# A change to a kernel

A Trainium2 kernel in raw Bass. Each change is traced through the code before it is run; then its result is given, and at the end why.

## The inputs

From the reference program:

~~~python
kernel_name = 'mk_recurrent_d1_jaxref_r8_f075e5'
~~~

The reference program's inputs, by name, type and shape:

~~~text
L0_attn_x: float32 [2, 1024, 128]
L0_attn_W_in: float32 [384, 128]
L0_attn_conv_w: float32 [192, 4]
L0_attn_conv_b: float32 [192]
L0_attn_W_gates: float32 [384, 192]
L0_attn_b_gates: float32 [384]
L0_attn_forget_base: float32 [192]
L0_attn_W_out: float32 [128, 192]
L0_ffn_Wqkv: float32 [6, 128, 3072]
L0_ffn_q_scale: float32 [6, 64]
L0_ffn_k_scale: float32 [6, 64]
L0_ffn_Wo: float32 [6, 1024, 128]
L0_ffn_ln_g: float32 [6, 128]
L0_ffn_ln_b: float32 [6, 128]
L0_ffn_W1: float32 [6, 128, 682]
L0_ffn_b1: float32 [6, 682]
L0_ffn_W2: float32 [6, 341, 128]
L0_ffn_b2: float32 [6, 128]
~~~

## The kernel

This version passes the check below. Parts that the changes do not touch are left out, as marked.

~~~python
import math
from contextlib import ExitStack
from dataclasses import dataclass
import numpy as np
import concourse.bass as bass
from concourse import mybir
F32 = mybir.dt.float32
I32 = mybir.dt.int32
F32R = mybir.dt.float32r
BF16 = mybir.dt.bfloat16
ALU = mybir.AluOpType
ACT = mybir.ActivationFunctionType
AX = mybir.AxisListType
P = 128
B, SEQ, DIM = 2, 1024, 128
TILES = SEQ // P
HIDDEN, CONV_K = 192, 4
HID_LO, HID_HI = P, HIDDEN - P
DEPTH, HEADS, DH, WINDOW = 6, 16, 64, 32
INNER = HEADS * DH
# ... lines 21 to 25 left out
LN_EPS = 1e-5
NORM_FLOOR_SQ = 1e-24
STEPS = DEPTH * TILES
# ... lines 29 to 34 stand in the diff
class Step:
    l: object
    t: int
    @property
    def fixed(self):
        return isinstance(self.l, int)
    @property
    def n(self):
        return self.l * TILES + self.t
    @property
    def tile(self):
        return self.t % TILES
    @property
    def layer(self):
        return self.l + self.t // TILES
    @property
    def first(self):
        return self.fixed and self.n == 0
    @property
    def past_first_layer(self):
        return not self.fixed or self.n >= TILES
    @property
    def last_layer(self):
        return self.fixed and self.l == DEPTH - 1
    def __add__(self, k):
        return Step(self.l, self.t + k)
    def __sub__(self, k):
# ... lines 62 to 87 stand in the diff
    for b in range(B):
# ... lines 89 to 93 left out
def pv_order(i):
    order = []
# ... lines 96 to 101 left out
def fill(order, i, what):
    if i.fixed:
        n = sum(len(order(Step(0, k))) for k in range(i.n)) + order(i).index(what)
        return n % 2, n // 2 + 1
    full = order(i)
    n = sum(len(order(Step(0, k))) for k in range(LOOP)) + full.index(what)
    return n % 2, i.l * (TILES * len(full) // 2) + (i.t - LOOP) * (len(full) // 2) + n // 2 + 1
def exists(order, i, what):
    return not i.fixed or (i.n >= 0 and what in order(i))
def build(nc, a):
    with ExitStack() as ctx:
        def sb(name, shape, dt=F32):
            return ctx.enter_context(nc.sbuf_tensor(name, shape, dt))
        def sem(name):
            return ctx.enter_context(nc.semaphore(name))
        x = sb("x", [P, B, 1 + SEQ])
        xmid = sb("xmid", [P, B, 1 + SEQ])
        branch = sb("branch", [P, B, SEQ])
        ident = sb("ident", [P, P])
# ... lines 121 to 128 stand in the diff
@dataclass(frozen=True)
# ... lines 130 to 137 stand in the diff
        def sb(name, shape, dt=F32):
            return ctx.enter_context(nc.sbuf_tensor(name, shape, dt))
        def sem(name):
            return ctx.enter_context(nc.semaphore(name))
# ... lines 142 to 152 left out
        s_set = sem("r_set")
# ... lines 154 to 158 left out
        with nc.Block() as block:
            @block.sync
            def _(sp):
                xin = a["x"].rearrange("b (t p) d -> p (b t) d", p=P)
                for q in range(X_PARTS):
                    sp.dma_start(xt(q * PART, PART).rearrange('p (t d) -> p t d', d=DIM), xin[:, q * PART:(q + 1) * PART, :]).then_inc(s_x[q], 16)
# ... lines 165 to 167 left out
                w.load_first(sp)
# ... lines 169 to 175 stand in the diff
                for part in range(3):
                    w.split_high(nc.gpsimd.tensor_copy, pool, 0, part)
                    w.split_low(nc.gpsimd, pool, 0, part)
            @block.vector
            def _(dve):
# ... lines 181 to 196 left out
                v.tensor_tensor(rstd[:, :], rstd[:, :], nw[:, :], ALU.mult).then_inc(s_nw, 1)
                dve.wait_ge(s_nw, 4)
                for t in range(NT):
                    v.tensor_scalar(xt(t), xt(t), mv[:, t, 0:1], rstd[:, t:t + 1],
                                    ALU.subtract, ALU.mult).then_inc(s_xn, 1)
                dve.wait_ge(s_const, 16)
                v.tensor_scalar(w.centre_w[:, :], ident[:, :], -1.0 / DIM, None, ALU.add).then_inc(w.centre_ready, 1)
            @block.scalar
# ... lines 205 to 211 stand in the diff
                for t in range(0, NT, 4):
                    act.wait_ge(s_tr, t // 4 + 1)
                    s.activation(x[:, t // TILES, 1 + (t % TILES) * P:1 + (t % TILES + 4) * P], ps[:, t // 4, :],
                                 ACT.Copy).then_inc(s_xT, 1)
                act.wait_ge(s_xT, NT // 4)
            @block.tensor
            def _(pe):
# ... lines 219 to 226 left out
def layer_tiles(nc, ctx, a, xmid):
    def sb(name, shape, dt=F32):
        return ctx.enter_context(nc.sbuf_tensor(name, shape, dt))
    def sem(name):
# ... lines 231 to 236 left out
    w.qk = per_stream("qk", [P, 2 * INNER])
# ... lines 238 to 256 left out
    w.wqkv_in, w.hi_ready, w.lo_ready = [[sem(f"w{n}_{what}") for n in "qkv"] for what in ("loaded", "high", "low")]
# ... lines 258 to 287 left out
        for part in range(3):
# ... lines 289 to 309 left out
def layers(nc, a, x, xmid, branch, ident, w, rec):
    with ExitStack() as ctx:
        def sb(name, shape, dt=F32):
            return ctx.enter_context(nc.sbuf_tensor(name, shape, dt))
# ... lines 314 to 323 left out
        qk = w.qk
        xsh = per_stream("xsh", [P, P])
        xs_hi, xs_lo = ([sb(f"xs_{n}{b}", [P, P], F32R) for b in range(B)] for n in ("hi", "lo"))
        sq = sb("sq", [P, 2 * INNER])
        ss, rinv = (per_stream(n, [P, 2 * HEADS + B]) for n in ("ss", "rinv"))
        newt, floored, lnv = (sb(n, [P, 2 * HEADS + B]) for n in ("newt", "floored", "log_ss"))
        t2 = sb("t2", [P, 2 * INNER])
        qkr = per_stream("qkr", [P, 2 * INNER])
        v_new = per_stream("v_new", [P, INNER])
# ... lines 333 to 337 left out
        ps_qn = [ctx.enter_context(nc.psum_tensor(f"ps_qn{i}", [P, COLS], F32)) for i in range(2)]
        ps_tr = [ctx.enter_context(nc.psum_tensor(f"ps_tr{i}", [P, COLS], F32)) for i in range(2)]
        ps_s = ctx.enter_context(nc.psum_tensor("ps_s", [P, HP, 2, 2 * WINDOW], F32))
# ... lines 341 to 362 stand in the diff
        VAR = P + B * P
        consts, cleared, centre_ready, lo_ready, wo_in, gb_in, w1_in, w2_in, b2_in = (
            w.consts, w.cleared, w.centre_ready, w.lo_ready, w.wo_in, w.gb_in, w.w1_in, w.w2_in, w.b2_in)
        qn_full, qn_done = [[sem(f"qn_{n}{i}") for i in range(2)] for n in ("filled", "evacuated")]
        tr_full, tr_done = [[sem(f"tr_{n}{i}") for i in range(2)] for n in ("filled", "evacuated")]
        pv_full, pv_done = [[sem(f"pv_{n}{i}") for i in range(2)] for n in ("filled", "evacuated")]
        def streams(name):
            return [sem(f"{name}{b}") for b in range(B)]
        tab_ready, mask_in, mask_ready, fx_in = sem("tab_ready"), sem("mask_loaded"), sem("mask_ready"), sem("fx_shifted")
        x_shifted, xs_high, xs_ready = map(streams, ("x_shifted", "xs_high", "xs_ready"))
        squared, ss_sum, newton, logged, rooted, added, qk_ready = map(streams, (
            "squared", "ss_sum", "newton", "logged", "rooted", "added", "qk_ready"))
        v_carried, v_moved, k_carried = map(streams, ("v_carried", "v_moved", "k_carried"))
        s_full, s_read = sem("scores_filled"), sem("scores_read")
        max_ready, exp_ready, sum_ready, rec_ready, probs_ready = map(streams, (
            "max_ready", "exp_ready", "sum_ready", "rec_ready", "probs_ready"))
# ... lines 379 to 387 stand in the diff
        def after_first(eng, semaphore, value, step):
            if not step.first:
                eng.wait_ge(semaphore, value)
        def wait_fill(eng, sems, order, i, what):
            if exists(order, i, what):
                bank, n = fill(order, i, what)
                eng.wait_ge(sems[bank], n)
# ... lines 395 to 413 left out
        with nc.Block() as block:
            @block.sync
            def _(sp):
# ... lines 417 to 479 left out
                def load_recurrent(i, b):
                    if (i.n, b) == (1, 0):
# ... lines 482 to 494 stand in the diff
                    if b == 0:
# ... lines 496 to 506 left out
            def _(pe):
                mm, tr = nc.tensor.matmul, nc.tensor.transpose
                def flat(t):
                    return t[:, :, :].rearrange("p b t -> p (b t)")
                def next_bank(i, what):
                    bank, n = fill(qn_order, i, what)
                    ring_free(pe, qn_done, bank, n)
                    return bank
# ... lines 515 to 641 left out
                def ffn_up(i, c):
# ... lines 643 to 649 left out
                    bank = next_bank(i, ("up", c))
# ... lines 651 to 702 stand in the diff
                    probs_v(i, b, 1)
                    qkv(i, b, (2,))
# ... lines 705 to 713 left out
                    else:
# ... lines 715 to 718 left out
                        transpose_qk(i, b, 0)
# ... lines 720 to 729 stand in the diff
                steps(pe, half)
            @block.scalar
            def _(act):
# ... lines 733 to 828 left out
                def ffn_gelu(i, c):
# ... lines 830 to 833 left out
                    act.wait_ge(qn_full[bank], k)
                    if c == 0 and not m.first:
                        wait_fill(act, pv_full, pv_order, i, ("out", 0))
# ... lines 837 to 904 stand in the diff
                    wait_fill(act, qn_full, qn_order, Step(l - 1, TILES - 1), ("qkv", 1, 2 * part + 1))
                    w.split_high(round_weights, act, l, part)
                def half(i, b):
                    new_layer = i.t == TILES - 1 and b == 1 and not i.last_layer
                    inverse_root(*norm_tile(i, b), i - 3)
                    evac_probs(i, b, 0)
# ... lines 911 to 916 stand in the diff
                    square(i, b, 2)
                    exps(*softmax_tile(i, b))
# ... lines 919 to 926 stand in the diff
                        ffn_gelu(i, 1)
# ... lines 928 to 930 left out
# ... lines 931 to 947 stand in the diff
                def rotate(i, b, c):
                    if not valid(i):
                        return
                    k, part = c // 2, slice(c * COLS, (c + 1) * COLS)
                    bank, n = fill(qn_order, i, ("qkv", b, c))
                    if c % 2 == 0:
                        if b:
                            dve.wait_ge(added[0], 2 * i.n + k + 1)
# ... lines 956 to 1060 left out
                def decay_rates():
                    n = 0
                    fb, tmp = rec.par[:, :, 7:8], soft_tmp
                    def link(ins):
                        nonlocal n
                        n += 1
                        ins.then_inc(softplus, 1)
                        dve.wait_ge(softplus, n)
# ... lines 1069 to 1075 stand in the diff
                    link(v.reciprocal(tmp[3][:, :, :], tmp[2][:, :, :]))
                    link(v.tensor_tensor(tmp[3][:, :, :], tmp[3][:, :, :], e[:, :, :], ALU.mult))
                    link(v.tensor_tensor(tmp[4][:, :, :], tmp[3][:, :, :], tmp[3][:, :, :], ALU.mult))
                    link(v.tensor_scalar(tmp[5][:, :, :], tmp[4][:, :, :], 1.0 / 17, 1.0 / 15, ALU.mult, ALU.add))
                    for k in (13, 11, 9, 7, 5, 3, 1):
                        link(v.tensor_tensor(tmp[5][:, :, :], tmp[5][:, :, :], tmp[4][:, :, :], ALU.mult))
                        link(v.tensor_scalar(tmp[5][:, :, :], tmp[5][:, :, :], 1.0 / k, None, ALU.add))
                    link(v.tensor_tensor(tmp[5][:, :, :], tmp[5][:, :, :], tmp[3][:, :, :], ALU.mult))
# ... lines 1084 to 1133 stand in the diff
                    less_max(*soft)
# ... lines 1135 to 1143 left out
                    else:
# ... lines 1145 to 1147 left out
                        square_sums(i, b)
# ... lines 1149 to 1155 stand in the diff
            @block.gpsimd
            def _(pool):
# ... lines 1158 to 1226 left out
                def spread_roots(i):
# ... lines 1228 to 1233 left out
                    g.tensor_tensor(diag[:, :, :], ident[:, :].unsqueeze(1).broadcast_to([P, B, P]),
                                    rinv[0][:, 2 * HEADS:].unsqueeze(2).broadcast_to([P, B, P]),
                                    ALU.mult).then_inc(diag_ready, 1)
                def low_x(t, b):
                    if not valid(t):
                        return
# ... lines 1240 to 1268 stand in the diff
                    newton_step(s, other, i - 3)
                    scale(s, other, 1)
# ... lines 1271 to 1284 left out
                        tables(i + 1)
# ... lines 1286 to 1292 stand in the diff
                g.tensor_copy(sel_bf[:, :], fsq[:, 0, :]).then_inc(mask_ready, 1)
                tables(Step(0, 0))
                low_x(Step(0, 0), 0)
                steps(pool, half)
def combine(nc, a, x, branch, ident, w):
    with ExitStack() as ctx:
        def sem(name):
            return ctx.enter_context(nc.semaphore(name))
# ... lines 1301 to 1349 left out
    half = np.arange(0, DH, 2, dtype=f)
# ... lines 1351 to 1355 left out
    scale = np.power(base[None, :], power[:, None]).astype(f)
# ... lines 1357 to 1378 left out
def kernel(L0_attn_x, L0_attn_W_in, L0_attn_conv_w, L0_attn_conv_b, L0_attn_W_gates, L0_attn_b_gates,
# ... lines 1380 to 1383 left out
    def arr(v):
        return np.ascontiguousarray(v)
    by_channel = np.stack([*np.asarray(L0_attn_conv_w).T, np.asarray(L0_attn_conv_b),
                           *np.asarray(L0_attn_b_gates).reshape(2, HIDDEN), np.asarray(L0_attn_forget_base)], 1)
    rec_par = np.stack([by_channel[0:HID_LO], np.concatenate([by_channel[HID_LO:], by_channel[HID_LO:]])], 1)
# ... lines 1389 to 1393 left out
    b1 = np.asarray(L0_ffn_b1)
# ... lines 1395 to 1403 stand in the diff
    }
# ... lines 1405 to 1410 left out
~~~

## The check

Each version is built for the chip and then run in the instruction-level simulator with its race detector on. The run must end, and the outputs must be finite and agree with the reference within bounds. A version can fail by a data race, a semaphore race, a deadlock, NaN or inf, wrong values, a read of memory that it has not written, or a refusal by the build. The simulator fills memory that was never written with NaN and refuses most reads of bytes that still belong to an earlier tile.

## Change 1, to the kernel above

~~~diff
--- before.py
+++ after.py
@@ -29,6 +29,8 @@
 LOOP = 6
 DRAIN = 5
 COLS = 512
+REC_TILES = 4
+TOK = SEQ // REC_TILES
 SM_G, SM_B, SM_B2, SM_VAL, SM_GATE = 0, 1, 2, 3, 6
 SMALL = 9
 @dataclass(frozen=True)
@@ -62,26 +64,24 @@
         return Step(self.l, self.t - k)
 def valid(step):
     return not step.fixed or 0 <= step.n < STEPS
-def rec_tiles(i, b):
-    h = 2 * (i.n - STEPS) + b
-    return [[k for k in range(TILES) if max(k - 1, 0) + stage == h] for stage in range(4)]
-def rec_step(k, stage):
-    h = max(k - 1, 0) + stage
-    return Step(DEPTH - 1, TILES + h // B)
-def rec_order(i, b):
-    hidden, gates, _, out = rec_tiles(i, b)
-    return ([("forget", k) for k in gates] + [("hidden", k) for k in hidden] + [("input", k) for k in gates]
-            + [("branch", k) for k in out])
+def rec_tile(i, b, stage):
+    half = 2 * (i.n - STEPS) + b - stage
+    return half // 2 if half % 2 == 0 and 0 <= half // 2 < REC_TILES else None
+HIDDEN_AT, GATES_AT, SCAN_AT, OUT_AT = range(4)
+def rec_fills(i, b, stage, names):
+    k = rec_tile(i, b, stage)
+    return [] if k is None else [(name, k, n) for name in names for n in range(2)]
 def qn_order(i):
     order = []
     for b in range(B):
         new = valid(i)
         up = b == 1 and valid(i - 4)
+        order += rec_fills(i, b, HIDDEN_AT, ["hidden"]) + rec_fills(i, b, GATES_AT, ["gate"])
         order += [("qkv", b, c) for c in range(4)] * new
         order += ["centre"] * (b == 0 and valid(i - 3))
         order += [("up", 0), ("up", 1)] * up + [("qkv", b, 4)] * new + [("up", 2)] * up
-        order += [("gate", i.tile)] * (b == 1 and new and i.n >= STEPS - TILES)
-        order += [("qkv", b, 5)] * new + rec_order(i, b)
+        order += [("qkv", b, 5)] * new
+        order += rec_fills(i, b, GATES_AT, ["rates", "rates_hi"]) + rec_fills(i, b, OUT_AT, ["branch"])
     return order
 def tr_order(i):
     order = []
@@ -121,8 +121,8 @@
         eps_col = sb("eps_col", [P, 1])
         s_const = sem("const_loaded")
         w = layer_tiles(nc, ctx, a, xmid)
-        rec = RecurrentTiles(sb("rec_w_in", [P, 2 * HIDDEN]), sb("rec_par", [P, 2, 8]), sb("rec_neg_b", [P, 2, 2]),
-                             sb("rec_c8", [P, 2, 1]), sb("rec_one", [P, 1]))
+        rec = RecurrentTiles(sb("rec_w_in", [P, 2 * HIDDEN]), sb("rec_par", [P, 2, 8]), sb("rec_half_b", [P, 2, 2]),
+                             sb("rec_c4", [P, 2, 1]), sb("rec_one", [P, 2]))
         normalise(nc, a, x, xmid, ident, eps_col, s_const, w, rec)
         layers(nc, a, x, xmid, branch, ident, w, rec)
         combine(nc, a, x, branch, ident, w)
@@ -130,8 +130,8 @@
 class RecurrentTiles:
     w_in: object
     par: object
-    neg_b: object
-    c8: object
+    half_b: object
+    c4: object
     one_col: object
 def normalise(nc, a, x, xmid, ident, eps_col, s_const, w, rec):
     with ExitStack() as ctx:
@@ -169,7 +169,8 @@
             @block.gpsimd
             def _(pool):
                 nc.gpsimd.memset(eps_col[:, :], LN_EPS).then_inc(s_set, 1)
-                nc.gpsimd.memset(rec.one_col[:, :], 1e-6).then_inc(s_set, 1)
+                nc.gpsimd.memset(rec.one_col[:, 0:1], 1.0 + 1e-6).then_inc(s_set, 1)
+                nc.gpsimd.memset(rec.one_col[:, 1:2], -math.log(2.0)).then_inc(s_set, 1)
                 nc.gpsimd.memset(x[:, :, 0:1], 0.0).then_inc(s_set, 1)
                 w.clear(nc.gpsimd)
                 pool.wait_ge(s_const, 16)
@@ -205,7 +206,7 @@
             def _(act):
                 s = nc.scalar
                 act.wait_ge(s_ve, 1)
-                act.wait_ge(s_set, 3)
+                act.wait_ge(s_set, 4)
                 s.activation(lnv[:, :], ve[:, :], ACT.Ln).then_inc(s_ln, 1)
                 act.wait_ge(s_ln, 1)
                 s.activation(rstd[:, :], lnv[:, :], ACT.Exp, scale=-0.5).then_inc(s_y0, 1)
@@ -341,22 +342,18 @@
         ps_pv = [ctx.enter_context(nc.psum_tensor(f"ps_pv{i}", [P, COLS], F32)) for i in range(2)]
         late = rot[:, :, :].rearrange("p t d -> p (t d)")
         gate = w.w_raw[:, :].rearrange("p (g t) -> p g t", g=3)
-        PADDED = B * (2 * HIDDEN + DIM)
-        wg_hi = late[:, 0:B * 2 * HIDDEN].rearrange("p (s n) -> p s n", s=B)
-        wo_hi = late[:, B * 2 * HIDDEN:PADDED].rearrange("p (s n) -> p s n", s=B)
-        wg_lo, wo_lo = late[:, PADDED:PADDED + 2 * HIDDEN], late[:, PADDED + 2 * HIDDEN:PADDED + 2 * HIDDEN + DIM]
-        def groups(flat, at):
-            return flat[:, at:at + 3 * P].rearrange("p (g t) -> p g t", g=3)
-        LEAD, RING = CONV_K - 1, 3
+        GATE_COLS = 2 * P + B * P
+        wg_lo, wg_hi = late[:, 0:GATE_COLS], late[:, GATE_COLS:2 * GATE_COLS]
+        wo_lo, wo_hi = late[:, 2 * GATE_COLS:2 * GATE_COLS + DIM], late[:, 2 * GATE_COLS + DIM:2 * GATE_COLS + 2 * DIM]
+        def groups(flat, at, width=TOK):
+            return flat[:, at:at + 3 * width].rearrange("p (g t) -> p g t", g=3)
+        LEAD = CONV_K - 1
         soft_tmp = [sb(f"softplus{i}", [P, 2, 1]) for i in range(7)]
-        hidden = [t[:, 3 * P * (RING + 1):3 * P * (RING + 1) + 3 * (LEAD + P)].rearrange("p (g t) -> p g t", g=3) for t in (t2, sq)]
-        conv = [groups(qk[1], 3 * P * k) for k in range(RING + 1)]
-        decay = [groups(t2, 3 * P * k) for k in range(RING)]
-        admit = [groups(sq, 3 * P * k) for k in range(RING)]
-        drive = [groups(t, 3 * P * RING) for t in (t2, sq)]
-        state = [groups(v_new[0], 3 * P * k) for k in range(2)]
+        hidden = [groups(t, 3 * TOK, LEAD + TOK) for t in (t2, qk[1])]
+        conv, decay, admit, drive = groups(qk[1], 0), groups(t2, 0), groups(sq, 0), groups(sq, 3 * TOK)
+        state = [groups(t, 0) for t in v_new]
         def token_tile(k):
-            return slice(k * P, (k + 1) * P)
+            return slice(k * TOK, (k + 1) * TOK)
         def stream_rows(b):
             return slice(HID_HI * b, HID_HI * (b + 1))
         DOWN = slice(P, P + B * P)
@@ -379,9 +376,8 @@
         diag_ready, fxn_ready, gel_ready = map(sem, ("diag_ready", "fxn_ready", "gelu_ready"))
         branch_in, rec_w, rec_wg, rec_par_in = sem("xn_copied"), sem("rec_w_loaded"), sem("rec_gate_w_loaded"), sem("rec_par_loaded")
         softplus, softplus_exp = sem("softplus"), sem("softplus_exp")
-        rec_gelu, rec_clear, rec_conv, rec_forget, rec_alpha, rec_var, rec_den, rec_log, rec_beta, rec_drive, rec_div, rec_h, rec_gate = map(sem, (
-            "rec_gelu", "rec_clear", "rec_conv", "rec_forget", "rec_alpha", "rec_var", "rec_den", "rec_log", "rec_beta", "rec_drive",
-            "rec_div", "rec_h", "rec_gate"))
+        rec_clear, rec_conv, rec_alpha, rec_var, rec_log, rec_beta, rec_admit, rec_drive, rec_h, rec_gate = map(sem, (
+            "rec_clear", "rec_conv", "rec_alpha", "rec_var", "rec_log", "rec_beta", "rec_admit", "rec_drive", "rec_h", "rec_gate"))
         NEWTON = 5
         def cols(step, lead):
             return slice(step.tile * P + lead, step.tile * P + lead + P)
@@ -482,13 +478,14 @@
                         sp.dma_start(branch[:, :, :], x[:, :, 1:]).then_inc(branch_in, 16)
                         sp.dma_start(rec.w_in[:, :], a["w_in_t"]).then_inc(rec_w, 16)
                         sp.dma_start(rec.par[:, :, :], a["rec_par"]).then_inc(rec_par_in, 16)
-                    if (i.n, b) == (STEPS, 0):
-                        sp.wait_ge(rec_clear, 1)
+                    if (i.n, b) == (STEPS - 1, 1):
+                        sp.wait_ge(tab_ready, STEPS)
                         sp.dma_start(wg_lo, a["w_gates_t"][0:HID_LO, :]).then_inc(rec_wg, 16)
                         sp.dma_start(wo_lo, a["w_out_t"][0:HID_LO, :]).then_inc(rec_wg, 16)
                         for s in range(B):
-                            sp.dma_start(wg_hi[stream_rows(s), s, :], a["w_gates_t"][HID_LO:HIDDEN, :]).then_inc(rec_wg, 16)
-                            sp.dma_start(wo_hi[stream_rows(s), s, :], a["w_out_t"][HID_LO:HIDDEN, :]).then_inc(rec_wg, 16)
+                            sp.dma_start(wg_hi[stream_rows(s), :], a["w_gates_t"][HID_LO:HIDDEN, :]).then_inc(rec_wg, 16)
+                            sp.dma_start(wo_hi[stream_rows(s), :], a["w_out_t"][HID_LO:HIDDEN, :]).then_inc(rec_wg, 16)
+                    if (i.n, b) == (STEPS, 1):
                         sp.wait_ge(qk_ready[0], 2 * STEPS)
                         sp.dma_start(w.tokens[:, :, :], a["x"].rearrange("b (t p) d -> p (b t) d", p=P)).then_inc(w.tokens_in, 16)
                 def half(i, b):
@@ -651,52 +648,62 @@
                     mm(ps_qn[bank][0:w, 0:B * P], w1[:, r:r + w], flat(fxn), start=True, stop=True)
                     mm(ps_qn[bank][0:w, B * P:2 * B * P], w1[:, FF + r:FF + r + w], flat(fxn),
                        start=True, stop=True).then_inc(qn_full[bank], 1)
-                def rec_gate_projection(i):
-                    if ("gate", i.tile) not in qn_order(i):
-                        return
-                    if i.n == STEPS - TILES:
+                def rec_from_x(i, b, what, stage, c0):
+                    k = rec_tile(i, b, stage)
+                    if k is None:
+                        return
+                    if (what, k) == ("hidden", 0):
                         pe.wait_ge(rec_w, 16)
                         pe.wait_ge(branch_in, 16)
-                    rec_from_x(next_bank(i, ("gate", i.tile)), i.tile, 0)
-                def rec_from_x(bank, k, c0):
-                    mm(ps_qn[bank][:, 0:B * P].rearrange("p (b t) -> p b t", b=B), rec.w_in[:, c0:c0 + HID_LO],
-                       branch[:, :, token_tile(k)], start=True, stop=True)
+                    bank = next_bank(i, (what, k, 0))
+                    mm(ps_qn[bank][:, :].rearrange("p (b t) -> p b t", b=B), rec.w_in[:, c0:c0 + HID_LO], branch[:, :, token_tile(k)],
+                       start=True, stop=True).then_inc(qn_full[bank], 1)
+                    bank = next_bank(i, (what, k, 1))
                     for s in range(B):
-                        last = mm(ps_qn[bank][stream_rows(s), B * P:3 * P], rec.w_in[:, c0 + HID_LO:c0 + HIDDEN],
-                                  branch[:, s, token_tile(k)], start=True, stop=True)
+                        last = mm(ps_qn[bank][stream_rows(s), 0:TOK], rec.w_in[:, c0 + HID_LO:c0 + HIDDEN], branch[:, s, token_tile(k)],
+                                  start=True, stop=True)
                     last.then_inc(qn_full[bank], 1)
-                def rec_from_conv(bank, k, c0):
-                    y, out = conv[k % len(conv)], ps_qn[bank]
-                    mm(out[:, 0:B * P].rearrange("p (b t) -> p b t", b=B), wg_lo[:, c0:c0 + HID_LO], y[:, 0:B, :], start=True, stop=False)
+                def rec_low(out, weights, tile, s):
+                    mm(out, weights, tile[:, s, :], start=True, stop=False)
+                def rec_high(out, weights, tile, s):
+                    return mm(out, weights[stream_rows(s), :], tile[stream_rows(s), 2, :], start=False, stop=True)
+                def rec_rates(i, b):
+                    k = rec_tile(i, b, GATES_AT)
+                    if k is None:
+                        return
+                    if k == 0:
+                        pe.wait_ge(rec_wg, 6 * 16)
+                    pe.wait_ge(rec_conv, 2 * CONV_K * (k + 1))
+                    banks = [next_bank(i, ("rates", k, s)) for s in range(B)]
+                    for what in range(2):
+                        part, c = slice(what * TOK, (what + 1) * TOK), slice(what * P, (what + 1) * P)
+                        for s in range(B):
+                            rec_low(ps_qn[banks[s]][:, part], wg_lo[:, c], conv, s)
+                        for s in range(B):
+                            last = rec_high(ps_qn[banks[s]][:, part], wg_hi[:, c], conv, s)
+                            if what == 1:
+                                last.then_inc(qn_full[banks[s]], 1)
+                    banks = [next_bank(i, ("rates_hi", k, s)) for s in range(B)]
+                    cs = [slice((2 + s) * P, (3 + s) * P) for s in range(B)]
                     for s in range(B):
-                        mm(out[:, s * P:(s + 1) * P], wg_hi[:, s, c0:c0 + HID_LO], y[:, 2, :], start=False, stop=(s == B - 1))
+                        rec_low(ps_qn[banks[s]][:, 0:TOK], wg_lo[:, cs[s]], conv, s)
                     for s in range(B):
-                        rows = stream_rows(s)
-                        mm(out[rows, B * P:3 * P], wg_lo[:, c0 + HID_LO:c0 + HIDDEN], y[:, s, :], start=True, stop=False)
-                        last = mm(out[rows, B * P:3 * P], wg_hi[:, s, c0 + HID_LO:c0 + HIDDEN], y[:, 2, :], start=False, stop=True)
-                    last.then_inc(qn_full[bank], 1)
-                def rec_output(bank, k):
-                    out = ps_qn[bank]
-                    mm(out[:, 0:B * P].rearrange("p (b t) -> p b t", b=B), wo_lo, gate[:, 0:B, token_tile(k)], start=True, stop=False)
+                        rec_high(ps_qn[banks[s]][:, 0:TOK], wg_hi[:, cs[s]], conv, s).then_inc(qn_full[banks[s]], 1)
+                def rec_output(i, b):
+                    k = rec_tile(i, b, OUT_AT)
+                    if k is None:
+                        return
+                    pe.wait_ge(rec_gate, k + 1)
+                    tile = gate[:, :, token_tile(k)]
+                    banks = [next_bank(i, ("branch", k, s)) for s in range(B)]
                     for s in range(B):
-                        last = mm(out[:, s * P:(s + 1) * P], wo_hi[:, s, :], gate[:, 2, token_tile(k)], start=False, stop=(s == B - 1))
-                    last.then_inc(qn_full[bank], 1)
-                def recurrent(i, b):
-                    hidden_k, gates, _, out = rec_tiles(i, b)
-                    for k in gates:
-                        if k == 0:
-                            pe.wait_ge(rec_wg, 6 * 16)
-                        pe.wait_ge(rec_conv, 2 * CONV_K * (k + 1))
-                        rec_from_conv(next_bank(i, ("forget", k)), k, 0)
-                    for k in hidden_k:
-                        rec_from_x(next_bank(i, ("hidden", k)), k, HIDDEN)
-                    for k in gates:
-                        rec_from_conv(next_bank(i, ("input", k)), k, HIDDEN)
-                    for k in out:
-                        pe.wait_ge(rec_gate, k + 1)
-                        rec_output(next_bank(i, ("branch", k)), k)
+                        rec_low(ps_qn[banks[s]][:, 0:TOK], wo_lo, tile, s)
+                    for s in range(B):
+                        rec_high(ps_qn[banks[s]][:, 0:TOK], wo_hi, tile, s).then_inc(qn_full[banks[s]], 1)
                 def half(i, b):
                     transpose_probs(i, b)
+                    rec_from_x(i, b, "hidden", HIDDEN_AT, HIDDEN)
+                    rec_from_x(i, b, "gate", GATES_AT, 0)
                     qkv(i, b, (0, 1))
                     probs_v(i, b, 0)
                     mask(i, b)
@@ -720,10 +727,10 @@
                         qkv(i, b, (4,))
                         ffn_broadcast(i)
                         ffn_up(i, 2)
-                        rec_gate_projection(i)
                     qkv(i, b, (5,))
                     scores(i, b)
-                    recurrent(i, b)
+                    rec_rates(i, b)
+                    rec_output(i, b)
                 pe.wait_ge(cleared, 1)
                 pe.wait_ge(centre_ready, 1)
                 pe.wait_ge(mask_ready, 2)
@@ -837,68 +844,97 @@
                     w = FF_CHUNKS[c][1]
                     f(hid[0:w, c, :, :].rearrange("p b t -> p (b t)"), ps_qn[bank][0:w, B * P:2 * B * P], ACT.Gelu,
                       bias=b1[0:w, len(FF_CHUNKS) + c:len(FF_CHUNKS) + c + 1], scale=1.0).then_inc(gel_ready, 1)
-                def rec_gelu_gate(i):
-                    what = ("gate", i.tile)
-                    if what not in qn_order(i):
-                        return
+                def rec_bank(i, what):
                     bank, n = fill(qn_order, i, what)
                     act.wait_ge(qn_full[bank], n)
-                    if i.n == STEPS - TILES:
+                    return bank
+                def both_streams(bank):
+                    return ps_qn[bank][:, :].rearrange("p (b t) -> p b t", b=B)
+                def rec_hidden(i, b):
+                    k = rec_tile(i, b, HIDDEN_AT)
+                    if k is None:
+                        return
+                    tile, old = hidden[k % 2], hidden[(k - 1) % 2]
+                    if k == 0:
+                        act.wait_ge(rec_clear, 1)
+                        act.wait_ge(added[1], 2 * STEPS)
+                    else:
+                        if k == 1:
+                            act.wait_ge(qk_ready[1], 2 * STEPS)
+                        else:
+                            act.wait_ge(rec_conv, 2 * CONV_K * (k - 1))
+                        for n in range(2):
+                            wait_fill(act, qn_done, qn_order, i - 1, ("hidden", k - 1, n))
+                        f(tile[:, :, 0:LEAD], old[:, :, TOK:TOK + LEAD], ACT.Copy)
+                    bank = rec_bank(i, ("hidden", k, 0))
+                    f(tile[:, 0:B, LEAD:], both_streams(bank), ACT.Copy).then_inc(qn_done[bank], 1)
+                    bank = rec_bank(i, ("hidden", k, 1))
+                    f(tile[:, 2, LEAD:], ps_qn[bank][:, 0:TOK], ACT.Copy).then_inc(qn_done[bank], 1)
+                def rec_gelu(i, b):
+                    k = rec_tile(i, b, GATES_AT)
+                    if k is None:
+                        return
+                    if k == 0:
                         act.wait_ge(lo_ready[2], DEPTH)
-                    f(gate[:, :, token_tile(i.tile)], rec_psum(bank), ACT.Gelu).then_inc(qn_done[bank], 1)
-                def rec_psum(bank):
-                    return ps_qn[bank][:, 0:3 * P].rearrange("p (g t) -> p g t", g=3)
-                def by_channel(out, in_, func, **params):
-                    for g, rows in ((0, slice(0, B)), (1, slice(B, 3))):
-                        last = f(out[:, rows, :], in_[:, rows, :], func, **{n: v[:, g, :] if n in ("bias", "scale") and not isinstance(v, float) else v
-                                                                           for n, v in params.items()})
-                    return last
-                def recurrent(i, b):
-                    hidden_k, gates, scans, out = rec_tiles(i, b)
-                    if 0 in hidden_k:
+                    bank = rec_bank(i, ("gate", k, 0))
+                    f(gate[:, 0:B, token_tile(k)], both_streams(bank), ACT.Gelu).then_inc(qn_done[bank], 1)
+                    bank = rec_bank(i, ("gate", k, 1))
+                    f(gate[:, 2, token_tile(k)], ps_qn[bank][:, 0:TOK], ACT.Gelu).then_inc(qn_done[bank], 1)
+                def rec_tanh(i, b):
+                    k = rec_tile(i, b, GATES_AT)
+                    if k is None:
+                        return
+                    if k == 0:
+                        act.wait_ge(softplus, 3)
+                        act.wait_ge(ss_sum[1], STEPS)
+                    else:
+                        act.wait_ge(rec_h, 3 * k)
+                    for s in range(B):
+                        bank = rec_bank(i, ("rates", k, s))
+                        f(decay[:, s, :], ps_qn[bank][:, 0:TOK], ACT.Tanh, bias=rec.half_b[:, 0, 0:1], scale=0.5)
+                        f(admit[:, s, :], ps_qn[bank][:, TOK:2 * TOK], ACT.Tanh, bias=rec.half_b[:, 0, 1:2],
+                          scale=0.5).then_inc(qn_done[bank], 1)
+                    for s in range(B):
+                        bank = rec_bank(i, ("rates_hi", k, s))
+                        mine, other = stream_rows(s), stream_rows(1 - s)
+                        f(decay[mine, 2, :], ps_qn[bank][mine, 0:TOK], ACT.Tanh, bias=rec.half_b[mine, 1, 0:1], scale=0.5)
+                        f(admit[mine, 2, :], ps_qn[bank][other, 0:TOK], ACT.Tanh, bias=rec.half_b[other, 1, 1:2],
+                          scale=0.5).then_inc(qn_done[bank], 1)
+                def rec_decay(i, b):
+                    k = rec_tile(i, b, GATES_AT)
+                    if k is None:
+                        return
+                    if k == 0:
+                        act.wait_ge(softplus, 27)
+                    for s in range(B):
+                        wait_fill(act, qn_done, qn_order, i, ("rates", k, s))
+                    f(decay[:, 0:B, :], decay[:, 0:B, :], ACT.Exp, bias=rec.c4[:, 0, :], scale=rec.c4[:, 0, :]).then_inc(rec_alpha, 1)
+                    for s in range(B):
+                        wait_fill(act, qn_done, qn_order, i, ("rates_hi", k, s))
+                    f(decay[:, 2, :], decay[:, 2, :], ACT.Exp, bias=rec.c4[:, 1, :], scale=rec.c4[:, 1, :]).then_inc(rec_alpha, 1)
+                def rec_softplus(i, b):
+                    if rec_tile(i, b, HIDDEN_AT) == 0:
                         act.wait_ge(softplus, 2)
                         f(soft_tmp[1][:, :, :], soft_tmp[0][:, :, :], ACT.Exp, scale=-1.0).then_inc(softplus_exp, 1)
-                    for k in gates:
-                        if k == 0:
-                            act.wait_ge(softplus, 3)
-                        bank, n = fill(qn_order, i, ("forget", k))
-                        act.wait_ge(qn_full[bank], n)
-                        if k >= RING:
-                            act.wait_ge(rec_h, 3 * (k - RING + 1))
-                        by_channel(decay[k % RING], rec_psum(bank), ACT.Exp, bias=rec.neg_b[:, :, 0:1], scale=-1.0).then_inc(qn_done[bank], 1)
-                    for k in hidden_k:
-                        bank, n = fill(qn_order, i, ("hidden", k))
-                        act.wait_ge(qn_full[bank], n)
-                        if k == 0:
-                            act.wait_ge(rec_clear, 2)
-                            act.wait_ge(ss_sum[1], STEPS)
-                        else:
-                            wait_fill(act, qn_done, qn_order, rec_step(k - 1, 0), ("hidden", k - 1))
-                            f(hidden[k % 2][:, :, 0:LEAD], hidden[(k - 1) % 2][:, :, P:P + LEAD], ACT.Copy)
-                        if k >= 2:
-                            act.wait_ge(rec_conv, 2 * CONV_K * (k - 1))
-                        f(hidden[k % 2][:, :, LEAD:], rec_psum(bank), ACT.Copy).then_inc(qn_done[bank], 1)
-                    for k in gates:
-                        bank, n = fill(qn_order, i, ("input", k))
-                        act.wait_ge(qn_full[bank], n)
-                        if k >= RING:
-                            act.wait_ge(rec_div, 2 * (k - RING + 1))
-                        by_channel(admit[k % RING], rec_psum(bank), ACT.Exp, bias=rec.neg_b[:, :, 1:2], scale=-1.0).then_inc(qn_done[bank], 1)
-                    for k in out:
-                        bank, n = fill(qn_order, i, ("branch", k))
-                        act.wait_ge(qn_full[bank], n)
-                        f(branch[:, :, token_tile(k)], rec_psum(bank)[:, 0:B, :], ACT.Copy).then_inc(qn_done[bank], 1)
-                    for k in scans:
-                        v = drive[k % 2]
-                        act.wait_ge(rec_var, 2 * (k + 1))
-                        f(v, v, ACT.Ln, bias=rec.one_col[:, :]).then_inc(rec_log, 1)
-                        act.wait_ge(rec_log, k + 1)
-                        f(v, v, ACT.Exp, scale=0.5).then_inc(rec_beta, 1)
-                    for k in gates:
-                        if k == 0:
-                            act.wait_ge(softplus, 27)
-                        act.wait_ge(rec_forget, 2 * (k + 1))
-                        by_channel(decay[k % RING], decay[k % RING], ACT.Exp, scale=rec.c8[:, :, :]).then_inc(rec_alpha, 1)
+                def rec_beta_half(i, b):
+                    k = rec_tile(i, b, SCAN_AT)
+                    if k is None:
+                        return
+                    act.wait_ge(rec_alpha, 2 * (k + 1))
+                    if k > 0:
+                        act.wait_ge(rec_h, 3 * k)
+                    f(drive, decay, ACT.Square).then_inc(rec_var, 1)
+                    act.wait_ge(rec_var, k + 1)
+                    f(drive, drive, ACT.Ln, bias=rec.one_col[:, 0:1], scale=-1.0).then_inc(rec_log, 1)
+                    act.wait_ge(rec_log, k + 1)
+                    f(drive, drive, ACT.Exp, bias=rec.one_col[:, 1:2], scale=0.5).then_inc(rec_beta, 1)
+                def rec_output(i, b):
+                    k = rec_tile(i, b, OUT_AT)
+                    if k is None:
+                        return
+                    for s in range(B):
+                        bank = rec_bank(i, ("branch", k, s))
+                        f(branch[:, s, token_tile(k)], ps_qn[bank][:, 0:TOK], ACT.Copy).then_inc(qn_done[bank], 1)
                 def round_weights(out, weights):
                     return f(out, weights, ACT.Copy)
                 def split_high(l, part):
@@ -911,6 +947,8 @@
                     square(i, b, 0)
                     evac_probs(i, b, 1)
                     square(i, b, 1)
+                    rec_softplus(i, b)
+                    rec_hidden(i, b)
                     evac_pv(i, b)
                     if i.t == 0 and b == 0 and i.past_first_layer:
                         split_high(i.layer, 2)
@@ -919,8 +957,10 @@
                     square(i, b, 3)
                     if b == 0:
                         ffn_square(i)
+                    rec_beta_half(i, b)
                     if b == 1 and valid(i - 4):
                         nc.scalar.preload_act_table(ACT.Gelu)
+                    rec_gelu(i, b)
                     evac_k(i, b)
                     if b == 1:
                         ffn_gelu(i, 0)
@@ -931,17 +971,19 @@
                     evac_q(i, b)
                     if b == 1:
                         ffn_gelu(i, 2)
-                        rec_gelu_gate(i)
+                    rec_tanh(i, b)
                     if b == 1 and valid(i - 4):
                         nc.scalar.preload_act_table_set("natural_log_exp_and_others")
                     if new_layer:
                         split_high(i.layer + 1, 1)
-                    recurrent(i, b)
+                    rec_decay(i, b)
+                    rec_output(i, b)
                 act.wait_ge(cleared, 1)
                 round_x(Step(0, 0), 0)
                 nc.scalar.preload_act_table_set("natural_log_exp_and_others")
                 steps(act, half)
-                wait_fill(act, qn_done, qn_order, Step(DEPTH - 1, TILES + DRAIN - 1), ("branch", TILES - 1))
+                for s in range(B):
+                    wait_fill(act, qn_done, qn_order, Step(DEPTH - 1, TILES + DRAIN - 1), ("branch", REC_TILES - 1, s))
             @block.vector
             def _(dve):
                 v = nc.vector
@@ -1069,7 +1111,7 @@
                     dve.wait_ge(rec_par_in, 16)
                     link(v.tensor_scalar(tmp[0][:, :, :], fb, -1.0, None, ALU.mult))
                     link(v.tensor_tensor(tmp[0][:, :, :], tmp[0][:, :, :], fb, ALU.max))
-                    link(v.tensor_scalar(rec.neg_b[:, :, :], rec.par[:, :, 5:7], -1.0, None, ALU.mult))
+                    link(v.tensor_scalar(rec.half_b[:, :, :], rec.par[:, :, 5:7], 0.5, None, ALU.mult))
                     dve.wait_ge(softplus_exp, 1)
                     e = tmp[1]
                     link(v.tensor_scalar(tmp[2][:, :, :], e[:, :, :], 2.0, None, ALU.add))
@@ -1084,50 +1126,50 @@
                     link(v.tensor_scalar(tmp[6][:, :, :], fb, 0.0, None, ALU.max))
                     link(v.tensor_scalar(tmp[5][:, :, :], tmp[5][:, :, :], 2.0, None, ALU.mult))
                     link(v.tensor_tensor(tmp[6][:, :, :], tmp[6][:, :, :], tmp[5][:, :, :], ALU.add))
-                    link(v.tensor_scalar(rec.c8[:, :, :], tmp[6][:, :, :], -8.0, None, ALU.mult))
-                def recurrent(i, b):
-                    hidden_k, gates, scans, _ = rec_tiles(i, b)
-                    if 0 in hidden_k:
+                    link(v.tensor_scalar(rec.c4[:, :, :], tmp[6][:, :, :], -4.0, None, ALU.mult))
+                def rec_conv1d(i, b):
+                    k = rec_tile(i, b, HIDDEN_AT)
+                    if k is None:
+                        return
+                    if k == 0:
                         decay_rates()
-                    for k in gates:
-                        e = decay[k % RING]
-                        wait_fill(dve, qn_done, qn_order, i, ("forget", k))
-                        v.tensor_scalar(e, e, 1.0, None, ALU.add).then_inc(rec_forget, 1)
-                        dve.wait_ge(rec_forget, 2 * k + 1)
-                        v.reciprocal(e, e).then_inc(rec_forget, 1)
-                    for k in hidden_k:
-                        wait_fill(dve, qn_done, qn_order, i, ("hidden", k))
-                        if k == 0:
-                            dve.wait_ge(qk_ready[1], 2 * STEPS)
-                        if k >= len(conv):
-                            dve.wait_ge(rec_drive, k - len(conv) + 1)
-                        for c in range(CONV_K):
-                            for pg, rows in ((0, slice(0, B)), (1, slice(B, 3))):
-                                src, y = hidden[k % 2][:, rows, c:c + P], conv[k % len(conv)][:, rows, :]
-                                if c == 0:
-                                    v.tensor_scalar(y, src, rec.par[:, pg, 0:1], rec.par[:, pg, 4:5], ALU.mult, ALU.add).then_inc(rec_conv, 1)
-                                else:
-                                    dve.wait_ge(rec_conv, 2 * CONV_K * k + 2 * (c - 1) + pg + 1)
-                                    v.scalar_tensor_tensor(y, src, rec.par[:, pg, c:c + 1], y, ALU.mult, ALU.add).then_inc(rec_conv, 1)
-                    for k in scans:
-                        e, z, h = decay[k % RING], drive[k % 2], state[k % 2]
-                        d = admit[k % RING]
-                        dve.wait_ge(rec_den, k + 1)
-                        v.reciprocal(d, d).then_inc(rec_div, 1)
-                        dve.wait_ge(rec_div, 2 * k + 1)
-                        dve.wait_ge(rec_drive, k + 1)
-                        v.tensor_tensor(z, z, d, ALU.mult).then_inc(rec_div, 1)
-                        dve.wait_ge(rec_div, 2 * k + 2)
-                        if k == 0:
-                            dve.wait_ge(v_moved[0], STEPS * 32)
-                            dve.wait_ge(v_carried[0], STEPS * 16)
-                        else:
-                            dve.wait_ge(rec_h, 3 * k)
-                        if k >= 2:
-                            dve.wait_ge(rec_gate, k - 1)
-                        for c in range(3):
-                            first = 0.0 if k == 0 else state[(k - 1) % 2][:, c, P - 1:P]
-                            v.tensor_tensor_scan(h[:, c, :], e[:, c, :], z[:, c, :], first, ALU.mult, ALU.add).then_inc(rec_h, 1)
+                        dve.wait_ge(qk_ready[1], 2 * STEPS)
+                    for n in range(2):
+                        wait_fill(dve, qn_done, qn_order, i, ("hidden", k, n))
+                    for c in range(CONV_K):
+                        for pg, rows in ((0, slice(0, B)), (1, slice(B, 3))):
+                            src, y = hidden[k % 2][:, rows, c:c + TOK], conv[:, rows, :]
+                            if c == 0:
+                                v.tensor_scalar(y, src, rec.par[:, pg, 0:1], rec.par[:, pg, 4:5], ALU.mult, ALU.add).then_inc(rec_conv, 1)
+                            else:
+                                dve.wait_ge(rec_conv, 2 * CONV_K * k + 2 * (c - 1) + pg + 1)
+                                v.scalar_tensor_tensor(y, src, rec.par[:, pg, c:c + 1], y, ALU.mult, ALU.add).then_inc(rec_conv, 1)
+                def rec_admit_conv(i, b):
+                    k = rec_tile(i, b, GATES_AT)
+                    if k is None:
+                        return
+                    for name in ("rates", "rates_hi"):
+                        for s in range(B):
+                            wait_fill(dve, qn_done, qn_order, i, (name, k, s))
+                    v.scalar_tensor_tensor(admit, admit, 1.0, conv, ALU.add, ALU.mult).then_inc(rec_admit, 1)
+                def rec_scan(i, b):
+                    k = rec_tile(i, b, SCAN_AT)
+                    if k is None:
+                        return
+                    dve.wait_ge(rec_admit, k + 1)
+                    dve.wait_ge(rec_beta, k + 1)
+                    v.tensor_tensor(drive, drive, admit, ALU.mult).then_inc(rec_drive, 1)
+                    dve.wait_ge(rec_drive, k + 1)
+                    if k < B:
+                        dve.wait_ge(v_moved[k], STEPS * 32)
+                        dve.wait_ge(v_carried[k], STEPS * 16)
+                    else:
+                        dve.wait_ge(rec_gate, k - 1)
+                    if k > 0:
+                        dve.wait_ge(rec_h, 3 * k)
+                    for c in range(3):
+                        first = 0.0 if k == 0 else state[(k - 1) % 2][:, c, TOK - 1:TOK]
+                        v.tensor_tensor_scan(state[k % 2][:, c, :], decay[:, c, :], drive[:, c, :], first, ALU.mult, ALU.add).then_inc(rec_h, 1)
                 def half(i, b):
                     soft = softmax_tile(i, b)
                     maxima(*soft)
@@ -1149,7 +1191,9 @@
                         ffn_gate(i, 2)
                         evac_v(i, b, 5)
                         take_out1(i)
-                    recurrent(i, b)
+                    rec_conv1d(i, b)
+                    rec_admit_conv(i, b)
+                    rec_scan(i, b)
                 dve.wait_ge(consts, 16)
                 steps(dve, half)
                 wait_fill(dve, pv_done, pv_order, Step(DEPTH - 1, TILES + DRAIN - 1), ("out", 0))
@@ -1240,29 +1284,19 @@
                     pool.wait_ge(xs_high[b], t.n + 1)
                     g.tensor_tensor(xs_lo[b][:, :], xsh[b][:, :], xs_hi[b][:, :].bitcast(F32),
                                     ALU.subtract).then_inc(xs_ready[b], 1)
-                def recurrent(i, b):
-                    hidden_k, gates, scans, _ = rec_tiles(i, b)
+                def rec_clear_lead(i, b):
                     if (i.n, b) == (STEPS - 1, 1):
-                        g.memset(late[:, 0:PADDED], 0.0).then_inc(rec_clear, 1)
-                    if 0 in hidden_k:
+                        pool.wait_ge(added[1], 2 * STEPS)
                         g.memset(hidden[0][:, :, 0:LEAD], 0.0).then_inc(rec_clear, 1)
-                    for k in scans:
-                        e, z, h = decay[k % RING], drive[k % 2], state[k % 2]
-                        pool.wait_ge(rec_alpha, k + 1)
-                        if k >= 2:
-                            pool.wait_ge(rec_h, 3 * (k - 1))
-                        g.tensor_tensor(z, e, e, ALU.mult).then_inc(rec_var, 1)
-                        pool.wait_ge(rec_var, 2 * k + 1)
-                        g.tensor_scalar(z, z, -1.0, 1.0, ALU.mult, ALU.add).then_inc(rec_var, 1)
-                        d = admit[k % RING]
-                        wait_fill(pool, qn_done, qn_order, rec_step(k, 1), ("input", k))
-                        g.tensor_scalar(d, d, 1.0, None, ALU.add).then_inc(rec_den, 1)
-                        pool.wait_ge(rec_beta, k + 1)
-                        g.tensor_tensor(z, z, conv[k % len(conv)], ALU.mult).then_inc(rec_drive, 1)
-                    for k in scans:
-                        pool.wait_ge(rec_h, 3 * (k + 1))
-                        part = gate[:, :, token_tile(k)]
-                        g.tensor_tensor(part, part, state[k % 2], ALU.mult).then_inc(rec_gate, 1)
+                def rec_gated(i, b):
+                    k = rec_tile(i, b, SCAN_AT)
+                    if k is None:
+                        return
+                    for n in range(2):
+                        wait_fill(pool, qn_done, qn_order, i - 1, ("gate", k, n))
+                    pool.wait_ge(rec_h, 3 * (k + 1))
+                    part = gate[:, :, token_tile(k)]
+                    g.tensor_tensor(part, part, state[k % 2], ALU.mult).then_inc(rec_gate, 1)
                 def half(i, b):
                     s, other = norm_tile(i, b)
                     new_layer = i.t == TILES - 1 and b == 1 and not i.last_layer
@@ -1286,7 +1320,8 @@
                     floor(i, b, i - 3)
                     if new_layer:
                         w.split_low(g, pool, i.layer + 1, 1)
-                    recurrent(i, b)
+                    rec_clear_lead(i, b)
+                    rec_gated(i, b)
                 pool.wait_ge(consts, 16)
                 pool.wait_ge(mask_in, 2 * 16)
                 g.tensor_copy(mask_bf[:, :, :], fc[:, :, :]).then_inc(mask_ready, 1)
@@ -1395,9 +1430,13 @@
     for c, (r, m) in enumerate(FF_CHUNKS):
         small[:, 0:m, SM_VAL + c] = b1[:, r:r + m]
         small[:, 0:m, SM_GATE + c] = b1[:, FF + r:FF + r + m]
+    gates_t = np.asarray(L0_attn_W_gates).T
+    forget, admit = gates_t[:, 0:HIDDEN], gates_t[:, HIDDEN:]
+    w_gates_t = np.concatenate([forget[:, 0:HID_LO], admit[:, 0:HID_LO], forget[:, HID_LO:], admit[:, HID_LO:],
+                                admit[:, HID_LO:], forget[:, HID_LO:]], 1)
     mask, sel = mask_constants()
     arrays = {
-        "x": arr(L0_attn_x), "w_in_t": arr(np.asarray(L0_attn_W_in).T), "w_gates_t": arr(np.asarray(L0_attn_W_gates).T),
+        "x": arr(L0_attn_x), "w_in_t": arr(np.asarray(L0_attn_W_in).T), "w_gates_t": arr(w_gates_t),
         "w_out_t": arr(np.asarray(L0_attn_W_out).T), "rec_par": arr(rec_par), "Wqkv": arr(L0_ffn_Wqkv), "Wo": arr(L0_ffn_Wo),
         "W1": arr(L0_ffn_W1), "W2": arr(L0_ffn_W2), "scales": arr(scales), "small": small,
         "rot": rotary_constants(), "mask": mask, "sel": sel, "no_keys": np.zeros((P, HP, WINDOW), np.float32), "ident": np.eye(P, dtype=np.float32),
~~~

### Trace

1. The hunks, in order.
 - Constants: `REC_TILES = 4`, `TOK = 256`.
 - Order: `rec_tile` replaces `rec_tiles`; `qn_order` gets hidden and gate fills at the head of a half, rates and branch at its end.
 - Prologue: `rec_half_b`, `rec_c4`, `rec_one [P, 2]`; `s_set` rises by 4 instead of 3.
 - Views: `wg_*`, `wo_*` in `late`; `hidden`, `conv`, `decay`, `admit`, `drive`, `state` in t2, sq, qk[1], v_new.
 - SP: weight loads at (STEPS-1, 1), token load at (STEPS, 1).
 - PE, ACT, DVE, Pool: the recurrent pipeline rewritten per stage.
 - Host: gate weights reordered.

2. Schedule. `half = 2*(i.n-STEPS)+b-stage`, kept when even. With S = STEPS = 48, hidden k runs at h = 2k (b = 0 of S+k), gates at 2k+1 (b = 1 of S+k), scan at 2k+2 (b = 0 of S+k+1), out at 2k+3 (b = 1 of S+k+1). For k = 3: hidden (51,0), gates (51,1), scan (52,0), out (52,1). DRAIN = 5 gives last step S+4 = 52. It fits, and the final wait's Step(DEPTH-1, 12) is step 52, where ("branch", 3, s) lies.

3. Bank order on PE against `qn_order`. PE issues hidden, gate at the head, after `transpose_probs`, then qkv, then at the end rates, rates_hi, branch. In b = 1: `order` lists gate, centre (b = 0 only), up 0 and 1, up 2, rates, rates_hi, branch. PE issues `rec_rates` before `rec_output`, matching. Each fill pair takes two alternate banks, since consecutive fills alternate by n % 2. `fill` counts from 0, so the removed `("gate", tile)` entries shift nothing in the earlier layers: they were only in the last layer.

4. PE waits in `rec_rates`: `banks = [next_bank(rates,0), next_bank(rates,1)]`, then fill. Can bank order deadlock? For rates 0, the previous occupant of that bank is an up or gate fill; ACT evacuates gate in `rec_gelu`, before `ffn_gelu`. At (48,1): gate 0, gate 1, up 0, up 1, up 2, rates 0, rates 1, rates_hi 0, rates_hi 1. Up 0 needs gate 0 evacuated: `rec_gelu` comes before `ffn_gelu(i, 0)`. Rates_hi needs rates evacuated by `rec_tanh`, which waits on `rates` fills first. `rec_tanh` for k=0 waits `softplus` 3 and `ss_sum[1]` 48; both come earlier. For k > 0 it waits `rec_h` 3k, from scan k-1 at half 2k, DVE's earlier half. No cycle.

5. Accumulation groups in rates: one bank holds two 256-column parts, columns 0:256 and 256:512. For what = 0: low start=True on bank s, then high start=False, stop. Then what = 1 low start=True on the same bank clears has_written for the whole bank, as the Trainium skill's PSUM page states, but group 0 is already complete; data stays. Closed. In `rates_hi` only columns 0:256, both s in different banks. M = 128 columns (64 forget, 64 admit), start row 0. Fine.

6. K and row matching of `rec_high`: weights[stream_rows(s)] is partitions 64s..64s+63, moving tile[stream_rows(s), 2]. Both start at 64s, legal. Packing: stream s high channels sit at partitions 64s of group 2. For `rec_from_x` high: out rows 64s from rec.w_in columns HID_LO..HIDDEN, 64 wide. Consistent.

7. rates_hi columns: cs[0] = columns 256:384 = forget_hi, admit_hi; cs[1] = 384:512 = admit_hi, forget_hi. For s = 0 forget lands in rows 0:64 = mine, admit in 64:128 = other; for s = 1 admit in rows 0:64 = other, forget in 64:128 = mine. ACT reads `ps_qn[bank][other]` into `admit[mine, 2]`, with bias `half_b[other, 1, 1:2]`. ACT input and output start at different quadrants; group 1 of rec_par holds the high channels twice, so the bias agrees. For s = 0 the input is at partition 64 and the output at 0, for s = 1 the reverse, bias at the input's. Legality of a shifted partition start is not forbidden by the Trainium skill, and the passing kernel's own use is not printed.

8. Tile space. `late` holds 2*512+256 = 1280 columns of rot (tile count × DH or so; TILES*? unprinted). The old use was 2*(384+128)*... PADDED = 2*(384*... )= 2*512 = 1024 plus 512 = 1536; new is 1280, smaller. GATE_COLS = 256+256 = 512 = 2*HIDDEN+128 = the host's 128+128+64*4 = 512. wo_hi rows from w_out_t[128:192] match. t2 is 2048 columns: decay 0:768, hidden 768:768+3*259 = 1545. qk[1]: conv 0:768, hidden 768:1545. sq: admit 0:768, drive 768:1536. state: v_new[0], v_new[1] each 768 of 1024. All fit.

9. Weight loads at (47,1) onto `late`: `tab_ready` ≥ 48. Does that show rot's readers done? `tables(i+1)` on Pool reads rot presumably to build tables; step 0 is explicit, so 48 fills finish reading `late`, if `tab_ready` rises once per tables call. The definition is left out. Every byte read is loaded: each wg_hi half by its stream, so the memset is not needed.

10. The `hidden[0]` lead memset on t2 at (47,1) waits `added[1]` 96. Who raises added[1]: the add per k, 2 per step per stream (`added[0]`, 2n+k+1). So after 96 the last add of stream 1 is done; t2 and its readers: the add reads t2, so 96 means done. But rotate is on DVE at (48,0) or so? Pool half (47,1) waits on DVE's work of rotates for (47,1): `evac`/rotate in DVE half b = 1 of step 47. `rec_clear_lead` is last in Pool's half; if the adds are Pool's own, they precede in the same half or in the next one. `if b: dve.wait_ge(added[0], ...)` shows DVE's rotate waiting for the adder of the other stream. If Pool adds stream 1's in the following half, this wait would block itself. The deciding lines are left out. `scale(s, other, 1)` in Pool works on norm_tile, an earlier tile, but qkv rotation occurs on evacuation or after. ACT also waits `added[1]` 96 in (48,0) `rec_hidden`, before `evac_pv`.

11. sq and ss_sum: `rec_tanh` first writes admit in sq with `ss_sum[1]` ≥ 48, the same guard as the old hidden[1] in sq. decay in t2 written at `rec_tanh`, after hidden's `added[1]` wait on ACT. drive in sq follows at scan 0, ordered after `rec_tanh` by `rec_alpha`.

12. qk[1] readers: conv at k = 0 waits `qk_ready[1]` 96, as before; hidden[1] at k = 1 waits the same on ACT. Is `qk_ready` the final reader of qk[1]? The old conv used only this wait too, from column 0 to 1536, so the same bytes are covered.

13. conv reuse: conv k+1 overwrites at half 2k+2 on DVE after `rec_admit_conv` k at 2k+1. PE's read of conv k is finished because `rec_admit_conv` waits on qn_done of all rates fills, and ACT waited for the full ones. DVE's admit read of conv precedes the conv k+1 write on the same queue: a WAR in program order; conv writes after waits on hidden evacuation. In the other direction hidden k+2 overwrites hidden k: ACT waits `rec_conv` 8(k+1), complete. hidden lead copy reads old after `wait_fill` of both qn_done. The copy is a RAW on ACT, and the waits close it. DVE's read of the lead: lead copy lacks its own increment, but qn_done comes from a later ACT instruction on the strict FIFO.

14. decay and admit reuse at k+1: `rec_tanh` waits `rec_h` 3(k+1). admit was read by drive multiply, before the scan. `rec_decay`: Exp with bias c4, scale c4: exp(c4*(tanh+1)), c4 = -4 softplus: sigmoid = (1+tanh)/2, -8*sp*sig matches. drive = exp(0.5 ln(1+1e-6-a²) - ln2) = beta/2; admit = (tanh+1)*conv = 2*sig*conv. Product is right. `1-a²+1e-6` stays positive.

15. rec_admit_conv at 2k+1 waits rates_hi evacuations, then reads admit whole; rec_scan waits `rec_admit`. State: `first` reads column 255 of state[(k-1)%2] after `rec_h` 3k. State k ≥ 2 waits `rec_gate` k-1. State[1] waits v_moved[1], v_carried[1]. The old state lay in v_new[0] with the same two waits, so the pattern is symmetric.

16. `gate` in `w.w_raw`: [P, 3, SEQ], written at (48,1) onward after `lo_ready[2]` 6. Output reads `gate` after `rec_gate`. ACT branch writes at columns of tile k at half 2k+3; PE reads branch tile k for hidden and gate at 2k, 2k+1. Ordered by data.

17. `w.tokens` load now at (48,1), after `qk_ready[0]` 96, with combine waiting tokens_in. Tokens' alias is left out, and its guard is unchanged. `branch` copy: no change.

18. `rec_beta_half` Square, Ln, Exp at b = 0 come before Gelu preload at b = 1. `rec_gelu` follows it at b = 1 when valid(i-4), steps 48 to 51: all gates. Tanh lies in the Gelu section; tables concern the build only.

19. Weighing. The riskiest access is the `hidden[0]` lead memset into t2, closed by `pool.wait_ge(added[1], 2 * STEPS)` if the adder ends within step 47. No printed line breaks order, so the forecast is a pass, with doubt over that unseen adder and the cross-partition tanh.

Verdict before the run: it passes the check (chance of passing: 69 in 100).

### Result

The version deadlocked.

~~~text
DeadlockException: Deadlock detected!
simulate(): machine quiescent with 13 timeline(s) still parked — deadlock:
  Core 0: ACT waits for DVE, DVE waits for ACT.
  Core 0: ACT is stuck at I-22252 (Activation, kernel.py:918): softplus (Sem194) is 0 and must be >= 2. DVE I-26560 (TensorScalarPtr, kernel.py:1112) would add 1, but comes 7 instructions after I-26549, where DVE is stuck; 26 more instructions would add to it.
  Core 0: DVE is stuck at I-26549 (TensorReduce, kernel.py:1046): exp_ready1 (Sem180) is 46 and must be >= 47. ACT I-22265 (Activation, kernel.py:813) would add 1, but comes 7 instructions after I-22252, where ACT is stuck; 1 more instruction would add to it.
[cut]
~~~

## Trying a fix

ACT holds at `act.wait_ge(softplus, 2)`, reached only in half (STEPS, 0) through `rec_softplus`, with the count at 0. The first two increments come from `decay_rates`, which DVE calls in `rec_conv1d`, at the end of its half. DVE stands seven instructions before the first, at a TensorReduce that needs `exp_ready1` 47 and sees 46. The missing increment is ACT I-22265, likely in `exps`, seven instructions behind the held Exp. The change moved this Exp from ACT's closing `recurrent` to before `rec_hidden`, and left `decay_rates` last on DVE. ACT must issue this half's `exps` before waiting. Moving the call before `rec_decay` restores the old order; moving `decay_rates` instead would split `rec_conv1d`. ACT's other printed `softplus` waits, 3 and 27, fall one half later and need no move.

~~~diff
--- before.py
+++ after.py
@@ -948,5 +948,4 @@
                     evac_probs(i, b, 1)
                     square(i, b, 1)
-                    rec_softplus(i, b)
                     rec_hidden(i, b)
                     evac_pv(i, b)
@@ -977,4 +976,5 @@
                     if new_layer:
                         split_high(i.layer + 1, 1)
+                    rec_softplus(i, b)
                     rec_decay(i, b)
                     rec_output(i, b)
~~~

ACT now issues this half's `exps` first, so DVE can reach `decay_rates`, raise `softplus` to 2 and then receive `softplus_exp`. No count changes, and `rec_tanh` still needs the result only in the next half. `rec_hidden`, no longer behind the held Exp, now meets `rec_clear` and `added[1]` 96 early, and Pool's clear waits on that same count. Left-out adders and first runs of the new stages keep a second deadlock or race possible. Chance of passing: 60 in 100.

The patched version failed with a data race.

~~~text
RaceCondition: Single-core race (core 0)
WRITE(qk1) without proper synchronization with prior op READ(qk1) which is DVE instruction #1916, but this WRITE is only synchronized with DVE instructions through #1915.
Prior Instruction I-26714 : DVE TensorScalarPtr wait:S[qn_evacuated0]>=389 out=[dt.float32@sq_set:[[2048, 128], [1, 768]]] in=[dt.float32@sq_set:[[2048, 128], [1, 768]], 1, dt.float32@qk1_set:[[2048, 128], [1, 768]]] op0=AluOpType.add reverse0=False op1=AluOpType.mult reverse1=False apply_transpose=False is_tensor_scalar_addr=False is_scalar_tensor_tensor=True is_tensor_tensor_scan=False negate_second_output=False  update:S[rec_admit]++1
[cut]
~~~

### A second try, on top of the first

The run passed the deadlock; the first cause held, and a race it hid now shows. The prior READ(qk1), DVE I-26714, is `rec_admit_conv`: it reads `conv` and raises `rec_admit`. Recounted from `qn_order`, its `qn_evacuated0` 389 is `rates_hi` of k = 1, half (49, 1). The WRITE's line is cut; the first printed write over those columns 0 to 767 is the c = 0 instruction of `rec_conv1d` for k = 2 in (50, 0). It waits only on hidden evacuations, which do not follow DVE #1916. For k = 1, softmax traffic likely ordered the pair. The change cut `conv` to one buffer and dropped the `rec_drive` wait. Before tile k, `rec_admit` must have reached k; the other printed reuses have their waits on `rec_h`, `rec_gate` or `rec_conv`.

~~~diff
--- before.py
+++ after.py
@@ -1135,4 +1135,6 @@
                         decay_rates()
                         dve.wait_ge(qk_ready[1], 2 * STEPS)
+                    else:
+                        dve.wait_ge(rec_admit, k)
                     for n in range(2):
                         wait_fill(dve, qn_done, qn_order, i, ("hidden", k, n))
~~~

`rec_admit` rises once per tile, so count k means that the read of tile k - 1 is complete before `conv` is overwritten. That read is issued in DVE's previous half, and its inputs do not depend on the new tile, so the wait cannot close a cycle. PE's reads are already covered by the evacuations DVE awaited. The remaining risk is a later hidden race at k = 2 or 3, where softmax traffic no longer helps, or in `combine`. Chance of passing: 77 in 100.

The patched version passed the check.

The run confirms that the moved call and the new wait together pass; it was not on a chip. With the deadlock fixed but no `rec_admit` wait, the race remained, so the last hunk cures what the check reports. Whether a chip needs it between two DVE instructions is not shown. "Softmax traffic likely ordered the pair" is a guess that no run tested. That the refused WRITE is the first one of `rec_conv1d` was inferred, since its line is cut; the pass with a wait before just that write bears it out. The first try was wrong that `rec_tanh` needs the result of the moved Exp: it waits for `softplus` 3, which DVE raises before it waits on `softplus_exp`. It is `rec_decay`, with its wait for 27, that needs the result, in the same later half. Given up: the early place of `rec_softplus`, and `rec_conv1d` issuing without waiting for the previous `rec_admit_conv`.

## Why change 1 failed

A wait in an in-order queue must not stand ahead of work that the awaited engine needs first. The rule comes from the first message and the code. The Trainium skill's PSUM page gives ScalarE and VectorE strict FIFO queues, and its page on debugging hangs names unsatisfiable semaphore waits as a cause. A chip would therefore hang too (not run). Before the change, the wait's last place in ACT's half protected these lines.

The second rule comes from the race message: the check does not take DVE's program order as proof that a read has completed before a later write to the same bytes. The write needs a wait on a semaphore ordered after the read, or an explicit drain. Before the change the last read of `conv` was Pool's drive multiply, and four buffers with the `rec_drive` wait for k >= 4 ordered each overwrite after it.

The trace in hindsight. No step followed `rec_softplus`. Step 4 closed with "No cycle" after treating only `softplus` 3 in `rec_tanh`, and never took up the wait for 2; for the half as a whole, "No cycle" is false. Comparing its new place in ACT's `half` with `decay_rates()`, still last on DVE, and asking who feeds `exp_ready` would have shown the cycle. Step 19's "No printed line breaks order" is therefore false, for the deadlock and for the race.

Step 13 closed the overwrite of `conv` by program order: "a WAR in program order". The second run refused exactly that read in `rec_admit_conv`, once the deadlock was gone. The patched version adds `dve.wait_ge(rec_admit, k)` there and passes.

Step 12 is wrong by 9 columns: the old `conv` ended at 1536, the new `hidden[1]` ends at 1545. Step 18's "tables concern the build only" is too broad: a function absent from the active table set gives wrong results at run time, which the inserted table loads normally prevent.

To carry over. When a change moves a cross-engine wait earlier in one in-order queue, list what now stands behind it and check whether the other engine needs any of that before it reaches the awaited increment. When a change cuts a ring of buffers to one, see that each overwrite by a compute instruction comes after a wait on an increment that is ordered after the last read or, where that read was by a compute instruction of the same engine, after an explicit drain; this check asked for one of these even between the two DVE instructions here. A wait already there is enough if it gives that order.
